# Packing high and low halves along the contraction axis in the score matmuls and the short FFN tile

A Trainium2 kernel in raw Bass, reviewed for correctness before it was run.

## The reference

~~~python
import numpy as np
import jax
import jax.numpy as jnp
def _softmax(x, axis=-1):
    return jax.nn.softmax(x, axis=axis)
def _gelu(x):
    return jax.nn.gelu(x, approximate=True)
def _silu(x):
    return jax.nn.silu(x)
def _sigmoid(x):
    return jax.nn.sigmoid(x)
def _layernorm(x, axis=-1, eps=1e-05):
    m = jnp.mean(x, axis=axis, keepdims=True)
    v = jnp.var(x, axis=axis, keepdims=True)
    return (x - m) / jnp.sqrt(v + eps)
def _scatter_add(tgt, idx, src, axis=0):
    return tgt.at[idx].add(src)
def _segment_sum(src, seg, n):
    return jax.ops.segment_sum(src, seg, n)
kernel_name = 'mk_flamingo_gated_d1_seqx_r4_7792cc'
def setup_inputs(seed: int=0):
    np.random.seed(seed)
    _w = jnp.asarray
    def _rec_inputs():
        import jax
        import jax.numpy as jnp
        _rk = jax.random.key(seed)
        x = -0.0003929 + 0.9999 * jax.random.normal(jax.random.fold_in(_rk, 1), (16, 128, 1024), jnp.float32)
        _lenS = 128 - jax.random.randint(jax.random.fold_in(_rk, 7), (16,), 0, max(1, 128 // 4) + 1, jnp.int32)
        _lenS2 = 128 - jax.random.randint(jax.random.fold_in(_rk, 8), (16,), 0, max(1, 128 // 4) + 1, jnp.int32)
        _ctx_4096P = jax.random.normal(jax.random.fold_in(_rk, 11), (16, 16, 1024), jnp.float32)
        _ctx_4096c = jax.random.dirichlet(jax.random.fold_in(_rk, 511), 0.3 * jnp.ones((16,), jnp.float32), (16, 128))
        _ctx_4096t = jnp.einsum('bsk,bkd->bsd', _ctx_4096c, _ctx_4096P)
        _ctx_4096t = _ctx_4096t * jax.lax.rsqrt(jnp.mean(jnp.square(_ctx_4096t)) + 1e-12) * 0.953939
        ctx_4096 = 2.81802e-05 + 1.00001 * (_ctx_4096t + 0.3 * jax.random.normal(jax.random.fold_in(_rk, 611), (16, 128, 1024), jnp.float32))
        _g = jax.random.normal(jax.random.fold_in(_rk, 9001), (2, 1), jnp.float32)
        _g = jnp.sign(_g) * jnp.maximum(jnp.abs(_g), 1.0) + (_g == 0) * 1.0
        g_xattn = _g[0]
        g_ffn = _g[1]
        return (x, ctx_4096, g_xattn, g_ffn)
    x, ctx_4096, g_xattn, g_ffn = _rec_inputs()
    def _L0_xattn_setup():
        import jax, jax.numpy as jnp
        import numpy as np
        EMBED = 1024
        HEADS = 32
        GROUP = 4
        KV_HEADS = HEADS // GROUP
        HEAD_DIM = EMBED // HEADS
        B, S = (2, 512)
        key = jax.random.key(seed)
        ks = jax.random.split(key, 7)
        scale = 0.02
        return {'queries': jax.random.normal(ks[0], (B, S, EMBED), dtype=jnp.float32), 'keys': jax.random.normal(ks[1], (B, S, EMBED), dtype=jnp.float32), 'values': jax.random.normal(ks[2], (B, S, EMBED), dtype=jnp.float32), 'Wq': jax.random.normal(ks[3], (EMBED, EMBED), dtype=jnp.float32) * scale, 'Wk': jax.random.normal(ks[4], (EMBED, KV_HEADS * HEAD_DIM), dtype=jnp.float32) * scale, 'Wv': jax.random.normal(ks[5], (EMBED, KV_HEADS * HEAD_DIM), dtype=jnp.float32) * scale, 'Wo': jax.random.normal(ks[6], (EMBED, EMBED), dtype=jnp.float32) * scale}
    _L0_xattn_all = _L0_xattn_setup()
    _L0_xattn_in = {k: v for k, v in _L0_xattn_all.items() if k in ('Wq', 'Wk', 'Wv', 'Wo')}
    del _L0_xattn_all
    def _L0_ffn_setup():
        import jax, jax.numpy as jnp
        import numpy as np
        D = 1024
        F = 2752
        B, S = (4, 512)
        key = jax.random.key(seed)
        k_x, k_g, k_u, k_d = jax.random.split(key, 4)
        scale = 0.02
        return {'x': jax.random.normal(k_x, (B, S, D), dtype=jnp.float32), 'W_gate': jax.random.normal(k_g, (F, D), dtype=jnp.float32) * scale, 'W_up': jax.random.normal(k_u, (F, D), dtype=jnp.float32) * scale, 'W_down': jax.random.normal(k_d, (D, F), dtype=jnp.float32) * scale}
    _L0_ffn_all = _L0_ffn_setup()
    _L0_ffn_in = {k: v for k, v in _L0_ffn_all.items() if k in ('W_gate', 'W_up', 'W_down')}
    del _L0_ffn_all
    return {'x': x, 'ctx_4096': ctx_4096, 'g_xattn': g_xattn, 'g_ffn': g_ffn, 'L0_xattn_Wq': _L0_xattn_in['Wq'], 'L0_xattn_Wk': _L0_xattn_in['Wk'], 'L0_xattn_Wv': _L0_xattn_in['Wv'], 'L0_xattn_Wo': _L0_xattn_in['Wo'], 'L0_ffn_W_gate': _L0_ffn_in['W_gate'], 'L0_ffn_W_up': _L0_ffn_in['W_up'], 'L0_ffn_W_down': _L0_ffn_in['W_down']}
def reference(x, ctx_4096, g_xattn, g_ffn, L0_xattn_Wq, L0_xattn_Wk, L0_xattn_Wv, L0_xattn_Wo, L0_ffn_W_gate, L0_ffn_W_up, L0_ffn_W_down):
    import jax
    import jax.numpy as jnp
    def _L0_xattn_ref(queries, keys, values, Wq, Wk, Wv, Wo):
        import jax, jax.numpy as jnp
        import numpy as np
        EMBED = 1024
        HEADS = 32
        GROUP = 4
        KV_HEADS = HEADS // GROUP
        HEAD_DIM = EMBED // HEADS
        B, S = (2, 512)
        b, s, _ = queries.shape
        q = (queries @ Wq).reshape(b, s, KV_HEADS, GROUP, HEAD_DIM)
        k = (keys @ Wk).reshape(b, s, KV_HEADS, HEAD_DIM)
        v = (values @ Wv).reshape(b, s, KV_HEADS, HEAD_DIM)
        scale = 1.0 / jnp.sqrt(jnp.asarray(HEAD_DIM, dtype=q.dtype))
        scores = jnp.einsum('bqhgd,bkhd->bhgqk', q, k) * scale
        attn = jax.nn.softmax(scores, axis=-1)
        out = jnp.einsum('bhgqk,bkhd->bqhgd', attn, v)
        out = out.reshape(b, s, EMBED)
        return out @ Wo
    def _L0_ffn_ref(x, W_gate, W_up, W_down):
        import jax, jax.numpy as jnp
        import numpy as np
        D = 1024
        F = 2752
        B, S = (4, 512)
        out_shape = x.shape[:-1] + (W_down.shape[0],)
        xt = x.reshape(-1, x.shape[-1])
        up = xt @ W_up.T
        gate = jax.nn.silu(xt @ W_gate.T)
        y = gate * up @ W_down.T
        return y.reshape(out_shape)
    x = x + jnp.tanh(g_xattn[0]) * _L0_xattn_ref(_layernorm(x, axis=-1), ctx_4096, ctx_4096, L0_xattn_Wq, L0_xattn_Wk, L0_xattn_Wv, L0_xattn_Wo)
    x = x + jnp.tanh(g_ffn[0]) * _L0_ffn_ref(_layernorm(x, axis=-1), L0_ffn_W_gate, L0_ffn_W_up, L0_ffn_W_down)
    return x
_drawn_inputs = setup_inputs
def setup_inputs(seed=0):
    import zlib
    import numpy as np
    out = dict(_drawn_inputs(seed))
    spreads = {}
    factors = {}
    for name, (base, spread) in spreads.items():
        noise = np.random.default_rng([zlib.crc32(name.encode()), seed]).standard_normal(out[name].shape)
        drawn = base * np.exp(spread * noise) if base else spread * noise
        out[name] = jnp.asarray(drawn.astype(out[name].dtype))
    for name, factor in factors.items():
        out[name] = (out[name] * factor).astype(out[name].dtype)
    return out
~~~

## The kernel before

This version passed the check below.

Parts that the change does not touch are left out, as marked.

~~~python
from contextlib import ExitStack
import concourse.bass as bass
from concourse import mybir
P = 128
BATCH, SEQ, D = 16, 128, 1024
HEADS, KV_HEADS, HD = 32, 8, 32
GQ = HEADS // KV_HEADS
F = 2752
EPS = 1e-5
SCALE = float(HD) ** -0.5
TOK = 512
NB = TOK // SEQ
NG = BATCH // NB
K8 = D // P
HALF = 512
NH = D // HALF
NQ = D // P
NKV = 2 * KV_HEADS * HD // P
FT = -(-F // P)
FR = F % P
MIX = FT - 2
NC = NQ + NKV + 2 * FT - 1
WKV, WFF = NQ, NQ + NKV
CS = 4
NO = D // P
NR = NO + FT
RS = 4
UNITS = NB * NH * GQ
PAIRS = UNITS // 2
BLOCKS = 4
TR_BANKS = (1, 0, 2, 3)
CHUNKS = FT // 2
YN = NB * NH
LOOPS = 4
STEPS = UNITS + 5
COL_STEP = {4: 1, 5: 3, 6: 8, 7: 10, 8: 16, 9: 18, 10: 33, 11: 34}
ROW_STEP = {0: 5, 1: 14, 2: 19, 3: 22}
def q_bank(i):
    return 3 + i if i < 2 else 6 + i % 2
def gate_tile(f):
    return WFF + 2 * f - (1 if f > MIX else 0)
def extra_slot(i):
    if i < 2:
# ... lines 44 to 47 left out
ACT = mybir.ActivationFunctionType
ALU = mybir.AluOpType
AX_X = mybir.AxisListType.X
def gated_cross_attention_ffn(nc, x, ctx_t, wc, wr, g_xattn, g_ffn, out):
    with ExitStack() as ctx:
# ... lines 53 to 67 left out
        wc_raw, _ = sb("wc_raw", [P, 2, K8 * P])
        wr_h, _ = sb("wr_h", [P, RS, D], F32R)
        wr_l, _ = sb("wr_l", [P, RS, D], F32R)
        wr_raw, _ = sb("wr_raw", [P, D])
        kc_h, _ = sb("kc_h", [P, 2, TOK], F32R)
        kc_l, _ = sb("kc_l", [P, 2, TOK], F32R)
        vc_h, _ = sb("vc_h", [P, NB, 2 * P], F32R)
        vc_l, _ = sb("vc_l", [P, NB, 2 * P], F32R)
        qo_h, o_qh = sb("qo_h", [P, 2 * GQ, TOK], F32R)
        qo_l, o_ql = sb("qo_l", [P, 2 * GQ, TOK], F32R)
        h_h = at("h_h", [P, 4, TOK], F32R, o_qh)
        h_l = at("h_l", [P, 4, TOK], F32R, o_ql)
        wx_h = at("wx_h", [P, 2, K8, P], F32R, o_qh + 4 * TOK * 4)
        wx_l = at("wx_l", [P, 2, K8, P], F32R, o_ql + 4 * TOK * 4)
# ... lines 82 to 84 left out
        xn, o_kb = sb("xn", [P, NB, D])
        kb_h = at("kb_h", [P, NB, HALF], F32R, o_kb)
        kb_l = at("kb_l", [P, NB, HALF], F32R, o_kb + 8192)
        ct_h = at("ct_h", [P, 2, K8, P], F32R, o_kb)
        ct_l = at("ct_l", [P, 2, K8, P], F32R, o_kb + 8192)
# ... lines 90 to 94 left out
        sg = at("sg", [P, 2, HALF], F32, o_pb)
        hf = at("hf", [P, 2, HALF], F32, o_pb + 4096)
        wo_raw = at("wo_raw", [P, 2, D], F32, o_pb)
        kn, _ = sb("kn", [P, 2, 2 * P])
# ... lines 99 to 109 left out
        ps = ctx.enter_context(nc.psum_tensor("ps", [P, 8, HALF], F32))
        def sem(name):
            return ctx.enter_context(nc.semaphore(name))
# ... lines 113 to 180 left out
        def _(sp):
            def load_wc(g, i, last, src=None):
                sp.wait_ge(wc_lo, wcn(g, i, last) - (0 if i == 0 else 1))
                sp.dma_start(wc_raw[:, i % 2, :], wc[i] if src is None else src).then_inc(wc_in[i % 2], 16)
            def load_wr(g, i, src=None):
                if i > 0:
                    sp.wait_ge(wr_lo, g * NR + (i if i != 7 else 5))
                sp.dma_start(wr_raw[:, :], wr[i] if src is None else src).then_inc(wr_in, 16)
            def load_ct(G, b, src):
                if b >= 2:
                    sp.wait_ge(ct_lo, G * NB + (b - 1))
                sp.dma_start(ct_raw[:, b % 2, :], src).then_inc(ct_in[b % 2], 16)
            def body(g, last):
                for i in (4, 5):
# ... lines 195 to 212 left out
                src = x[g * NB:(g + 1) * NB] if last else x[bass.ds(g * NB, NB), :, :]
                sp.dma_start(x1[:, :, :], src.rearrange("t p n -> p t n")).then_inc(x1_in, 16)
                load_wr(g, 7)
                if not last:
# ... lines 217 to 221 left out
                if not last:
                    sp.wait_ge(kv_done, g * NB + 2 * NB)
                    src = x[bass.ds(g * NB + NB, NB), :, :]
                    sp.dma_start(xn[:, :, :], src.rearrange("t p n -> p t n")).then_inc(xn_in, 16)
                with sp.Fori(0, LOOPS) as i:
                    for c in range(4):
# ... lines 228 to 261 left out
            for i in (2, 3):
                load_wc(0, i, False)
            with sp.Fori(0, NG - 1) as g:
                body(g, False)
            body(NG - 1, True)
            sp.wait_ge(stored, 16 * NB * NG + 1)
        @block.gpsimd
        def _(pool):
# ... lines 270 to 281 left out
            def body(g, last):
                pool.wait_ge(xt1_done, g * 8 + 8)
                pool.wait_ge(kv_done, g * NB + NB)
                pool.sem_inc(passed, 1)
                for buf in (kb_h, kb_l, vp_h, vp_l):
                    ins = nc.gpsimd.memset(buf[:, :, :].bitcast(F32) if buf in (kb_h, kb_l)
                                           else buf[:, :, :, :].bitcast(F32), 0.0)
                ins.then_inc(kb_zero, 1)
                for n in range(UNITS):
                    pool.wait_ge(inverted, g * UNITS + (n + 1))
                    p = pb[:, n % 4, :].rearrange("p (j k) -> p j k", j=4)
                    r = bass.AP(rinv, (n % 4) * 4, [[16, P], [1, 4], [0, P]])
                    nc.gpsimd.tensor_tensor(p, p, r, ALU.mult).then_inc(normed, 1)
                for t in range(NB):
                    rsqrt(g, t, mv2, g * (2 * NB) + (NB + t + 1), rs2)
# ... lines 297 to 301 left out
            with pool.Fori(0, NG - 1) as g:
                body(g, False)
            body(NG - 1, True)
        @block.scalar
        def _(act):
            def copy(out, in_, scale=1.0):
                return nc.scalar.activation(out, in_, ACT.Copy, scale=scale)
            def split_wc(g, i, last, extra=0):
                act.wait_ge(wc_in[i % 2], wc_arrived(g, i, last) + extra)
                copy(column_slot(i)[0], wc_raw[:, i % 2, :].rearrange("p (k m) -> p k m", k=K8)).then_inc(wc_hi, 1)
            def split_wr(g, i, extra=0):
                if i in (5, 6):
                    act.wait_ge(wo_in[i - 5], g * 16 + 16)
                    copy(wr_h[:, i % RS, :], wo_raw[:, i - 5, :]).then_inc(wr_hi, 1)
                else:
                    act.wait_ge(wr_in, g * (16 * (NR - 2)) + 16 * (i + 1 if i < 5 else i - 1) + extra)
                    copy(wr_h[:, i % RS, :], wr_raw[:, :]).then_inc(wr_hi, 1)
            def split_ct(G, b):
                act.wait_ge(ct_in[b % 2], ct_arrived(G, b))
                if b >= 2:
                    act.wait_ge(kv_done, G * NB + (b - 1))
                copy(ct_h[:, b % 2, :, :], ct_raw[:, b % 2, :].rearrange("p (k m) -> p k m", k=K8)).then_inc(ct_hi, 1)
            def kv_out(G, b):
                act.wait_ge(kv_done, G * NB + (b + 1))
                if b >= 2:
                    act.wait_ge(kt_done, G * NB + (b - 1))
                copy(kn[:, b % 2, :], ps[:, b % 2, 0:2 * P]).then_inc(k_nat, 1)
                copy(vc_h[:, b, :], ps[:, b % 2, 2 * P:4 * P]).then_inc(v_hi, 1)
            def kt_out(G, b):
                act.wait_ge(kt_done, G * NB + (b + 1))
                copy(kc_h[:, :, b * P:(b + 1) * P],
                     ps[:, 2 + b % 2, 0:2 * P].rearrange("p (a m) -> p a m", a=2)).then_inc(k_hi, 1)
            def xt_out(G, t, h, done, hi, bank):
                act.wait_ge(done, G * 8 + (2 * t + h + 1))
                copy(xt_h[:, 4 * h:4 * h + 4, t * P:(t + 1) * P],
                     ps[:, bank, :].rearrange("p (k m) -> p k m", k=4)).then_inc(hi, 1)
            def q_out(g, i):
                act.wait_ge(wc_used, used(g, i))
                copy(qo_h[:, i, :], ps[:, q_bank(i), :], SCALE).then_inc(q_hi, 1)
            def pt_out(g, n):
                m, gi = n // 2, n % 2
                act.wait_ge(pt_done, g * UNITS + (n + 1))
                if m >= 2:
                    act.wait_ge(pv_done, g * PAIRS + (m - 1))
                copy(pt_h[:, m % 2, :, gi * P:(gi + 1) * P],
                     ps[:, 3 + n % 2, :].rearrange("p (j q) -> p j q", j=4)).then_inc(pt_hi, 1)
            def exps(g, n):
                act.wait_ge(maxed, g * UNITS + (n + 1))
                if n >= 4:
                    act.wait_ge(pt_done, g * UNITS + (n - 3))
                for j in range(4):
                    ins = nc.scalar.activation(pb[:, n % 4, j * P:(j + 1) * P], ps[:, n % 3, j * P:(j + 1) * P],
                                               ACT.Exp, bias=nmx[:, n % 4, j:j + 1],
                                               accum_out=sums[:, n % 4, j:j + 1])
                ins.then_inc(exped, 1)
            def o_out(g, m):
                k, b = m // NB, m % NB
                act.wait_ge(pv_done, g * PAIRS + (m + 1))
                copy(qo_h[:, 2 * k:2 * k + 2, b * P:(b + 1) * P],
                     ps[:, 5, 0:2 * P].rearrange("p (g q) -> p g q", g=2)).then_inc(o_hi, 1)
            def hidden(g, f, fi, before, after):
                s = f % 2
                rows = P if f != MIX else FR
                act.wait_ge(wc_used, used(g, gate_tile(f)) + fi * 8)
                act.wait_ge(up_free, g * FT + (f + (1 if f < MIX else 2)) + fi * 4)
                if f == MIX:
                    nc.scalar.activation(sg[0:FR, 0, :], ps[0:FR, 0, :], ACT.Silu)
                    copy(sg[0:FR, 1, :], ps[FR:P, 0, :]).then_inc(gate_free, 1)
                else:
                    nc.scalar.activation(sg[:, s, :], ps[:, 2 * s, :], ACT.Silu).then_inc(gate_free, 1)
                before()
                act.wait_ge(up_free, g * FT + (f + 3) + fi * 4)
                copy(h_h[0:rows, f % 4, :], hf[0:rows, s, :]).then_inc(h_hi, 1)
                after()
            def body(g, last):
# ... lines 377 to 400 left out
                G = g + 1
# ... lines 402 to 433 left out
                with act.Fori(0, LOOPS) as i:
                    for c in range(4):
# ... lines 436 to 440 left out
                        hidden(g, c, i, before, after)
                for f in range(4 * LOOPS, FT):
                    def before(f=f):
                        if f < MIX:
                            split_wr(g, 8 + f)
                            split_wc(g, 16 + 2 * f, last)
                        else:
                            if not last:
                                split_wc(G, f - MIX, False)
                            split_wr(g, 8 + f)
                    def after(f=f):
# ... lines 452 to 454 left out
                if not last:
                    for q in range(2 * NB):
                        xt_out(G, q // 2, q % 2, xt1_done, xt1_hi, TR_BANKS[q % 4])
                        if q in (3, 5):
                            split_wc(G, 2 + q // 5, False)
            split_ct(0, 0)
            for i in range(NKV):
                act.wait_ge(kv_in[i], 16)
                copy(wc_h[:, i, :, :], kv_raw[:, i, :].rearrange("p (k m) -> p k m", k=K8)).then_inc(wc_hi, 1)
            split_ct(0, 1)
            act.wait_ge(gates_in, 32)
            nc.scalar.activation(tg[:, :], gates[:, :], ACT.Tanh).then_inc(tg_ready, 1)
            act.wait_ge(tg_ready, 1)
            copy(tg[:, :], tg[:, :]).then_inc(gate_free, 2)
            def xt1(t):
                for h in range(2):
# ... lines 471 to 479 left out
            kt_out(0, 1)
            split_wc(0, 0, False)
            xt1(2)
            xt1(3)
            split_wc(0, 1, False)
            kv_out(0, 3)
            kt_out(0, 2)
            kt_out(0, 3)
            split_wc(0, 2, False)
            split_wc(0, 3, False)
            with act.Fori(0, NG - 1) as g:
                body(g, False)
            body(NG - 1, True)
        @block.vector
        def _(dve):
            def minus(out, whole, hi):
                return nc.vector.tensor_tensor(out, whole, hi.bitcast(F32), ALU.subtract)
            def split_wc(g, i, last, extra=0):
                dve.wait_ge(wc_hi, wcn(g, i, last) + 1 + extra)
                hi, lo = column_slot(i)
                minus(lo, wc_raw[:, i % 2, :].rearrange("p (k m) -> p k m", k=K8), hi).then_inc(wc_lo, 1)
            def split_wr(g, i, extra=0):
                dve.wait_ge(wr_hi, g * NR + (i + 1) + extra)
                raw = wo_raw[:, i - 5, :] if i in (5, 6) else wr_raw[:, :]
                minus(wr_l[:, i % RS, :], raw, wr_h[:, i % RS, :]).then_inc(wr_lo, 1)
            def split_ct(G, b):
                dve.wait_ge(ct_hi, G * NB + (b + 1))
                minus(ct_l[:, b % 2, :, :], ct_raw[:, b % 2, :].rearrange("p (k m) -> p k m", k=K8),
                      ct_h[:, b % 2, :, :]).then_inc(ct_lo, 1)
            def v_out(G, b):
                dve.wait_ge(v_hi, G * NB + (b + 1))
                minus(vc_l[:, b, :], ps[:, b % 2, 2 * P:4 * P], vc_h[:, b, :]).then_inc(v_lo, 1)
            def k_out(G, b):
                dve.wait_ge(k_hi, G * NB + (b + 1))
                minus(kc_l[:, :, b * P:(b + 1) * P], ps[:, 2 + b % 2, 0:2 * P].rearrange("p (a m) -> p a m", a=2),
                      kc_h[:, :, b * P:(b + 1) * P]).then_inc(k_lo, 1)
            def xt_out(G, t, h, hi, lo, bank):
                dve.wait_ge(hi, G * 8 + (2 * t + h + 1))
                where = (slice(None), slice(4 * h, 4 * h + 4), slice(t * P, (t + 1) * P))
                minus(xt_l[where], ps[:, bank, :].rearrange("p (k m) -> p k m", k=4), xt_h[where]).then_inc(lo, 1)
            def q_out(g, i):
                dve.wait_ge(q_hi, g * NQ + (i + 1))
                nc.vector.scalar_tensor_tensor(qo_l[:, i, :], ps[:, q_bank(i), :], SCALE, qo_h[:, i, :].bitcast(F32),
                                               ALU.mult, ALU.subtract).then_inc(q_lo, 1)
            def build_kb(g, a, b):
                for kb, kc in ((kb_h, kc_h), (kb_l, kc_l)):
                    for j in range(4):
                        rows = slice(j * HD, (j + 1) * HD)
                        ins = nc.vector.tensor_copy(kb[rows, b, j * P:(j + 1) * P],
                                                    kc[rows, a, b * P:(b + 1) * P].bitcast(F32))
                ins.then_inc(kb_built, 1)
            def build_vp(g, m):
                a, b = m // NB // 2, m % NB
                for vp, vc in ((vp_h, vc_h), (vp_l, vc_l)):
                    dst = bass.AP(vp, (m % 2) * 4 * P, [[8 * P, P], [P + HD, 4], [1, HD]])
                    ins = nc.vector.tensor_copy(dst, vc[:, b, a * P:(a + 1) * P].rearrange("p (j d) -> p j d", j=4).bitcast(F32))
                ins.then_inc(vp_built, 1)
            def row_max(g, n):
                dve.wait_ge(s_done, g * UNITS + (n + 1))
                nc.vector.tensor_reduce(nmx[:, n % 4, :], ps[:, n % 3, :].rearrange("p (j k) -> p j k", j=4),
                                        AX_X, ALU.max, negate=True).then_inc(maxed, 1)
            def invert(g, n):
                dve.wait_ge(exped, g * UNITS + (n + 1))
                nc.vector.reciprocal(rinv[:, n % 4, :], sums[:, n % 4, :]).then_inc(inverted, 1)
            def pt_out(g, n):
                m, gi = n // 2, n % 2
                dve.wait_ge(pt_hi, g * UNITS + (n + 1))
                where = (slice(None), m % 2, slice(None), slice(gi * P, (gi + 1) * P))
                minus(pt_l[where], ps[:, 3 + n % 2, :].rearrange("p (j q) -> p j q", j=4), pt_h[where]).then_inc(pt_lo, 1)
            def o_out(g, m):
                k, b = m // NB, m % NB
                dve.wait_ge(o_hi, g * PAIRS + (m + 1))
                where = (slice(None), slice(2 * k, 2 * k + 2), slice(b * P, (b + 1) * P))
                minus(qo_l[where], ps[:, 5, 0:2 * P].rearrange("p (g q) -> p g q", g=2), qo_h[where]).then_inc(o_lo, 1)
            def stats(G, t, src, counted, done):
                for h in range(2):
                    ins = nc.vector.bn_stats(st[:, t % 2, 6 * h:6 * h + 6], src[:, t, h * HALF:(h + 1) * HALF])
                ins.then_inc(counted, 1)
                dve.wait_ge(counted, G * NB + (t + 1))
                dve.sem_inc(passed, 1)
                nc.vector.bn_aggr(mv[:, t, :], st[:, t % 2, :]).then_inc(done, 1)
            def normalise(G, t, dst, src, rs, done):
                dve.wait_ge(rs, G * NB + (t + 1))
                nc.vector.tensor_scalar(dst, src, mv[:, t, 0:1], rstd[:, t:t + 1],
                                        ALU.subtract, ALU.mult).then_inc(done, 1)
            def hidden(g, f, fi, before, after):
                s = f % 2
                rows = P if f != MIX else FR
                dve.wait_ge(gate_free, g * FT + (f + 3) + fi * 4)
                if f == MIX:
                    nc.vector.tensor_tensor(hf[0:FR, s, :], sg[0:FR, 0, :], sg[0:FR, 1, :], ALU.mult).then_inc(up_free, 1)
                    before()
                else:
                    before()
                    dve.wait_ge(wc_used, used(g, gate_tile(f) + 1) + fi * 8)
                    nc.vector.tensor_tensor(hf[:, s, :], sg[:, s, :], ps[:, 2 * s + 1, :], ALU.mult).then_inc(up_free, 1)
                dve.wait_ge(h_hi, g * FT + (f + 1) + fi * 4)
                minus(h_l[0:rows, f % 4, :], hf[0:rows, s, :], h_h[0:rows, f % 4, :]).then_inc(h_lo, 1)
                after()
            def add_y(g, c, fi, ids=range(YN)):
                for idx in ids:
                    t, d = idx // NH, idx % NH
                    dve.wait_ge(y_done, g * (CHUNKS * YN) + (c * YN + idx + 1) + fi * (2 * YN))
                    place = x1[:, t, d * HALF:(d + 1) * HALF]
                    nc.vector.scalar_tensor_tensor(place, ps[:, 4 + idx % 4, :], tg[:, 1:2], place,
                                                   ALU.mult, ALU.add).then_inc(y_free, 1)
            def body(g, last):
                dve.wait_ge(kb_zero, g + 1)
                dve.wait_ge(k_lo, g * NB + NB)
                dve.wait_ge(v_lo, g * NB + NB)
                for b in range(NB):
                    build_kb(g, 0, b)
                build_vp(g, 0)
                build_vp(g, 1)
                for i in (0, 1):
                    q_out(g, i)
                for n in range(STEPS + 1):
                    k, r = n // 8, n % 8
                    if 1 <= n < UNITS + 1:
# ... lines 599 to 616 left out
                    if n >= 11 and n % 2 == 1 and n <= 17:
                        b = (n - 11) // 2
                        dve.wait_ge(s_done, g * UNITS + (8 + 2 * b + 2))
                        build_kb(g, 1, b)
                for e in range(4):
# ... lines 622 to 624 left out
                G = g + 1
                dve.wait_ge(x1_in, g * 16 + 16)
                for t in range(NB):
                    dve.wait_ge(o_done, g * NB + (t + 1))
                    for d in range(NH):
                        place = x1[:, t, d * HALF:(d + 1) * HALF]
                        nc.vector.scalar_tensor_tensor(place, ps[:, 2 * t + d, :], tg[:, 0:1], place,
                                                       ALU.mult, ALU.add).then_inc(x1_add, 1)
                    dve.wait_ge(x1_add, g * YN + (2 * t + 2))
                    stats(g, t, x1, st2, mv2)
# ... lines 635 to 704 left out
                else:
# ... lines 706 to 710 left out
                    add_y(g, 10, 0, (0, 1))
                    split_wc(G, 2, False)
                    xt1(2)
                    add_y(g, 10, 0, (2, 3))
                    xt1(3)
                    split_wc(G, 3, False)
                    add_y(g, 10, 0, (4, 5, 6, 7))
            nc.vector.memset(st[:, 0, :], 0.0).then_inc(up_free, 2)
            nc.vector.memset(st[:, 1, :], 0.0).then_inc(y_free, 4)
            dve.wait_ge(up_free, 2)
            dve.wait_ge(y_free, 4)
            split_ct(0, 0)
            for i in range(NKV):
                dve.wait_ge(wc_hi, i + 1)
                minus(wc_l[:, i, :, :], kv_raw[:, i, :].rearrange("p (k m) -> p k m", k=K8),
                      wc_h[:, i, :, :]).then_inc(wc_lo, 1)
            split_ct(0, 1)
# ... lines 728 to 745 left out
            k_out(0, 1)
            split_wc(0, 0, False)
            xt1(2)
            xt1(3)
            split_wc(0, 1, False)
            v_out(0, 3)
            k_out(0, 2)
            k_out(0, 3)
            split_wc(0, 2, False)
            split_wc(0, 3, False)
            with dve.Fori(0, NG - 1) as g:
                body(g, False)
            body(NG - 1, True)
        @block.tensor
        def _(pe):
            def three(out, w_h, w_l, m_h, m_l, first, last):
                pe.matmul(out, w_h, m_h, start=first, stop=False)
                pe.matmul(out, w_h, m_l, start=False, stop=False)
                return pe.matmul(out, w_l, m_h, start=False, stop=last)
            def column_tile(out, i, ks):
                hi, lo = column_slot(i)
                for k in ks:
                    ins = three(out, hi[:, k, :], lo[:, k, :], xt_h[:, k, :], xt_l[:, k, :],
                                k == 0, k == K8 - 1)
                return ins
            def q_tile(g, i, ks):
                if ks[0] == 0:
                    pe.wait_ge(wc_lo, wcn(g, i, False) + 1)
                    if i >= 4:
                        pe.wait_ge(q_lo, g * NQ + (i - 1))
                ins = column_tile(ps[:, q_bank(i), :], i, ks)
                if ks[-1] == K8 - 1:
                    ins.then_inc(wc_used, 1)
            def scores(g, n):
                k, b, gi = n // 8, n % 8 // 2, n % 2
                a, iq = k // 2, 2 * k + gi
                pe.wait_ge(q_lo, g * NQ + (iq + 1))
                pe.wait_ge(kb_built, g * (2 * NB) + (a * NB + b + 1))
                if n >= 3:
                    pe.wait_ge(exped, g * UNITS + (n - 2))
                toks = slice(b * P, (b + 1) * P)
                three(ps[:, n % 3, :], qo_h[:, iq, toks], qo_l[:, iq, toks], kb_h[:, b, :], kb_l[:, b, :],
                      True, True).then_inc(s_done, 1)
            def transpose_p(g, n):
                pe.wait_ge(normed, g * UNITS + (n + 1))
                if n >= 2:
                    pe.wait_ge(pt_lo, g * UNITS + (n - 1))
                for j in range(4):
                    ins = pe.transpose(ps[:, 3 + n % 2, j * P:(j + 1) * P], pb[:, n % 4, j * P:(j + 1) * P], ident[:, :])
                ins.then_inc(pt_done, 1)
            def weigh_values(g, m):
                pe.wait_ge(pt_lo, g * UNITS + (2 * m + 2))
                pe.wait_ge(vp_built, g * PAIRS + (m + 1))
                if m >= 1:
                    pe.wait_ge(o_lo, g * PAIRS + m)
                for j in range(4):
                    ins = three(ps[:, 5, 0:2 * P], vp_h[:, m % 2, j, :], vp_l[:, m % 2, j, :],
                                pt_h[:, m % 2, j, :], pt_l[:, m % 2, j, :], j == 0, j == 3)
                ins.then_inc(pv_done, 1)
            def o_part(e, t, d):
                toks, cols = slice(t * P, (t + 1) * P), slice(d * HALF, (d + 1) * HALF)
                return three(ps[:, 2 * t + d, :], qo_h[:, e, toks], qo_l[:, e, toks],
                             wr_h[:, e % RS, cols], wr_l[:, e % RS, cols], e == 0, e == NO - 1)
            def kv(G, b):
                pe.wait_ge(ct_lo, G * NB + (b + 1))
                if b >= 2:
                    pe.wait_ge(v_lo, G * NB + (b - 1))
                for k in range(K8):
                    ins = three(ps[:, b % 2, :].rearrange("p (s m) -> p s m", s=CS),
                                ct_h[:, b % 2, k, :], ct_l[:, b % 2, k, :], wc_h[:, :, k, :], wc_l[:, :, k, :],
                                k == 0, k == K8 - 1)
                ins.then_inc(kv_done, 1)
            def kt(G, b):
                pe.wait_ge(k_nat, G * NB + (b + 1))
                if b >= 2:
                    pe.wait_ge(k_lo, G * NB + (b - 1))
                for a in range(2):
                    ins = pe.transpose(ps[:, 2 + b % 2, a * P:(a + 1) * P], kn[:, b % 2, a * P:(a + 1) * P], ident[:, :])
                ins.then_inc(kt_done, 1)
            def xt(src, h, bank, done):
                for c in range(4):
                    k = 4 * h + c
                    ins = pe.transpose(ps[:, bank, c * P:(c + 1) * P], src[:, k * P:(k + 1) * P], ident[:, :])
                ins.then_inc(done, 1)
            def gate_up(g, f, fi, last):
                s = f % 2
                for u in range(2):
                    i = gate_tile(f) + u
                    pe.wait_ge(wc_lo, wcn(g, i, last) + 1 + fi * 8)
                    pe.wait_ge(up_free if u else gate_free, g * FT + (f + 1) + fi * 4)
                    if not last and f < 2 and f + u > 0:
                        pe.wait_ge(k_lo if f else v_lo, g * NB + (2 * NB - (1 if f and not u else 0)))
                    column_tile(ps[:, 2 * s + u, :], i, range(K8)).then_inc(wc_used, 1)
            def y_part(c, idx, us):
                t, d = idx // NH, idx % NH
                toks, cols = slice(t * P, (t + 1) * P), slice(d * HALF, (d + 1) * HALF)
                for u in us:
                    s, r = (2 * c + u) % 4, FR if 2 * c + u == MIX else P
                    ins = three(ps[:, 4 + idx % 4, :], h_h[0:r, s, toks], h_l[0:r, s, toks],
                                wr_h[0:r, s, cols], wr_l[0:r, s, cols], u == 0, u == 1)
                return ins
            def down(g, c, fi, ids=range(YN)):
                if ids[0] == 0:
                    pe.wait_ge(wr_lo, g * NR + (NO + 2 * c + 2) + fi * 4)
                    pe.wait_ge(h_lo, g * FT + (2 * c + 2) + fi * 4)
                for idx in ids:
                    pe.wait_ge(y_free, g * (CHUNKS * YN) + (c * YN + idx + 1) + fi * (2 * YN))
                    y_part(c, idx, (0, 1)).then_inc(y_done, 1)
            def body(g, last):
                pe.wait_ge(xt1_lo, g * 8 + 8)
                pe.wait_ge(k_lo, g * NB + NB)
                q_tile(g, 0, range(K8))
                pe.wait_ge(y_free, g * (CHUNKS * YN) + 4)
                q_tile(g, 1, range(K8))
                for n in range(STEPS):
                    k, r = n // 8, n % 8
                    if k < 3 and r < 7:
                        lo, hi = r * 16 // 7, (r + 1) * 16 // 7
                        for i in range(2):
                            ks = [w - 8 * i for w in range(lo, hi) if w // 8 == i]
                            if ks:
                                q_tile(g, 2 * k + 2 + i, ks)
# ... lines 868 to 871 left out
                    if k == 3:
                        if r == 0:
                            pe.wait_ge(o_lo, g * PAIRS + PAIRS // 2)
                            pe.wait_ge(q_lo, g * NQ + NQ)
                        if r % NH == 0:
                            pe.wait_ge(wr_lo, g * NR + (r // NH + 1))
# ... lines 878 to 889 left out
                for e in range(4):
                    for d in range(NH):
                        ins = o_part(e, 2, d)
                    ins.then_inc(o_first, 1)
                for t in range(NB):
                    for e in range(4, NO):
                        if t == 0:
                            pe.wait_ge(wr_lo, g * NR + (e + 1))
                        for d in range(NH):
                            ins = o_part(e, t, d)
                    ins.then_inc(o_done, 1)
                G = g + 1
                def xt2(t):
# ... lines 903 to 909 left out
                if not last:
                    pe.wait_ge(wc_lo, wcn(g, WKV + 3, False) + 1)
                    pe.wait_ge(x1_add, g * YN + 2)
                    kv(G, 0)
# ... lines 914 to 939 left out
                down(g, 9, 0)
                pe.wait_ge(wc_lo, wcn(g, gate_tile(MIX), last) + 1)
                pe.wait_ge(gate_free, g * FT + (MIX + 1))
                column_tile(ps[:, 0, :], gate_tile(MIX), range(K8)).then_inc(wc_used, 1)
                gate_up(g, FT - 1, 0, last)
                if not last:
                    def xt1(t):
                        pe.wait_ge(xn1_ready, g * NB + (NB + t + 1))
                        for h in range(2):
                            q = 2 * t + h
                            if q == 1:
                                pe.wait_ge(gate_free, g * FT + (MIX + 3))
                            elif q == 2:
                                pe.wait_ge(gate_free, g * FT + (MIX + 4))
                            elif q == 3:
                                pe.wait_ge(up_free, g * FT + (MIX + 4))
                            elif q >= 4:
                                pe.wait_ge(xt1_lo, g * 8 + (8 + q - 3))
# ... lines 958 to 965 left out
                else:
                    pe.wait_ge(wr_lo, g * NR + (NR - 1))
                    pe.wait_ge(h_lo, g * FT + (FT - 1))
                    for idx in range(4):
                        pe.wait_ge(y_free, g * (CHUNKS * YN) + ((CHUNKS - 1) * YN + idx + 1))
                        y_part(CHUNKS - 1, idx, (0,))
                    pe.wait_ge(wr_lo, g * NR + NR)
                    pe.wait_ge(h_lo, g * FT + FT)
                    for idx in range(4):
                        y_part(CHUNKS - 1, idx, (1,)).then_inc(y_done, 1)
                    down(g, CHUNKS - 1, 0, (4, 5, 6, 7))
            def xt1_first(t):
# ... lines 978 to 996 left out
            with pe.Fori(0, NG - 1) as g:
                body(g, False)
            body(NG - 1, True)
def kernel(x, ctx_4096, g_xattn, g_ffn, L0_xattn_Wq, L0_xattn_Wk, L0_xattn_Wv, L0_xattn_Wo,
           L0_ffn_W_gate, L0_ffn_W_up, L0_ffn_W_down):
    import numpy as np
    import concourse.bacc as bacc
    from concourse.bass_utils import run_bass_kernel_spmd
    def columns(w):
        n = w.shape[1] // P
        return w.reshape(K8, P, n, P).transpose(2, 1, 0, 3).reshape(n, P, K8 * P)
    def heads(w):
        return w.reshape(D, 2, 4, GQ, HD).transpose(0, 1, 3, 2, 4).reshape(D, D)
    wq, wk, wv, wo = (np.asarray(w) for w in (L0_xattn_Wq, L0_xattn_Wk, L0_xattn_Wv, L0_xattn_Wo))
    wg, wu, wd = np.asarray(L0_ffn_W_gate).T, np.asarray(L0_ffn_W_up).T, np.asarray(L0_ffn_W_down).T
    whole = MIX * P
    order = np.r_[0:whole, F - FR:F, whole:F - FR]
    wg, wu, wd = wg[:, order], wu[:, order], wd[order]
    def gate_and_up(lo, hi):
        tiles = np.stack([columns(wg[:, lo:hi]), columns(wu[:, lo:hi])], axis=1)
        return tiles.reshape(-1, P, K8 * P)
    mix = columns(np.concatenate([wg[:, whole:whole + FR], wu[:, whole:whole + FR]], axis=1))
    wc = np.concatenate([columns(heads(wq)), columns(np.concatenate([wk, wv], axis=1)),
                         gate_and_up(0, whole), mix, gate_and_up(whole + FR, F)], axis=0)
    wo_rows = heads(wo.T).T.reshape(NO, P, D)
    pad = np.zeros((P - FR, D), wd.dtype)
    wd_rows = np.concatenate([wd[:whole + FR], pad, wd[whole + FR:]], axis=0).reshape(FT, P, D)
    wr = np.concatenate([wo_rows, wd_rows], axis=0)
    ctx_t = np.asarray(ctx_4096).reshape(BATCH, SEQ, K8, P).transpose(0, 3, 2, 1).reshape(BATCH, P, K8 * SEQ)
    nc = bacc.Bacc("TRN2", target_bir_lowering=False, num_devices=1)
    given = {"x": np.asarray(x), "ctx_t": ctx_t, "wc": wc, "wr": wr,
             "g_xattn": np.asarray(g_xattn), "g_ffn": np.asarray(g_ffn)}
    arrays, args = {}, []
    for name, a in given.items():
        a = np.ascontiguousarray(a)
        arrays[f"in_{name}"] = a
        args.append(nc.dram_tensor(f"in_{name}", a.shape, mybir.dt.from_np(a.dtype), kind="ExternalInput").ap())
    out = nc.dram_tensor("out", (BATCH, SEQ, D), F32, kind="ExternalOutput").ap()
    gated_cross_attention_ffn(nc, *args, out)
    r = run_bass_kernel_spmd(nc, [arrays], core_ids=[0])
    return r.results[0]["out"]
~~~

## The change

Each half of the score columns (two heads) uses only 64 of the 128 contraction rows, because the key operand is block diagonal over four heads. The change fills the idle 64 rows with the low part of the query and duplicates the key high part there, so one full-height matmul gives hi·hi plus lo·hi and a 64-row matmul adds hi·lo. `qo_h` carries heads 0 and 1, and `qo_l` carries heads 2 and 3. The 64-row FFN tile gets the same treatment: its low part goes into the upper half of `h_h`, and the matching `W_down` rows are stored twice instead of padded with zeros.

~~~diff
--- before.py
+++ after.py
@@ -17,8 +17,9 @@
 NQ = D // P
 NKV = 2 * KV_HEADS * HD // P
 FT = -(-F // P)
 FR = F % P
+H2 = P // 2
 MIX = FT - 2
 NC = NQ + NKV + 2 * FT - 1
 WKV, WFF = NQ, NQ + NKV
 CS = 4
@@ -336,9 +337,10 @@
                 copy(xt_h[:, 4 * h:4 * h + 4, t * P:(t + 1) * P],
                      ps[:, bank, :].rearrange("p (k m) -> p k m", k=4)).then_inc(hi, 1)
             def q_out(g, i):
                 act.wait_ge(wc_used, used(g, i))
-                copy(qo_h[:, i, :], ps[:, q_bank(i), :], SCALE).then_inc(q_hi, 1)
+                copy(qo_h[0:H2, i, :], ps[0:H2, q_bank(i), :], SCALE)
+                copy(qo_l[H2:P, i, :], ps[H2:P, q_bank(i), :], SCALE).then_inc(q_hi, 1)
             def pt_out(g, n):
                 m, gi = n // 2, n % 2
                 act.wait_ge(pt_done, g * UNITS + (n + 1))
                 if m >= 2:
@@ -518,16 +520,21 @@
                 where = (slice(None), slice(4 * h, 4 * h + 4), slice(t * P, (t + 1) * P))
                 minus(xt_l[where], ps[:, bank, :].rearrange("p (k m) -> p k m", k=4), xt_h[where]).then_inc(lo, 1)
             def q_out(g, i):
                 dve.wait_ge(q_hi, g * NQ + (i + 1))
-                nc.vector.scalar_tensor_tensor(qo_l[:, i, :], ps[:, q_bank(i), :], SCALE, qo_h[:, i, :].bitcast(F32),
-                                               ALU.mult, ALU.subtract).then_inc(q_lo, 1)
+                for q, rows, others in ((qo_h, slice(0, H2), slice(H2, P)), (qo_l, slice(H2, P), slice(0, H2))):
+                    ins = nc.vector.scalar_tensor_tensor(q[others, i, :], ps[rows, q_bank(i), :], SCALE,
+                                                         q[rows, i, :].bitcast(F32), ALU.mult, ALU.subtract)
+                ins.then_inc(q_lo, 1)
             def build_kb(g, a, b):
-                for kb, kc in ((kb_h, kc_h), (kb_l, kc_l)):
-                    for j in range(4):
-                        rows = slice(j * HD, (j + 1) * HD)
-                        ins = nc.vector.tensor_copy(kb[rows, b, j * P:(j + 1) * P],
-                                                    kc[rows, a, b * P:(b + 1) * P].bitcast(F32))
+                for j in range(4):
+                    for half in range(2):
+                        rows = slice(half * H2 + j % 2 * HD, half * H2 + j % 2 * HD + HD)
+                        src = slice(j * HD, (j + 1) * HD)
+                        keys, cols = slice(b * P, (b + 1) * P), slice(j * P, (j + 1) * P)
+                        nc.vector.tensor_copy(kb_h[rows, b, cols], kc_h[src, a, keys].bitcast(F32))
+                        if rows == src:
+                            ins = nc.vector.tensor_copy(kb_l[rows, b, cols], kc_l[src, a, keys].bitcast(F32))
                 ins.then_inc(kb_built, 1)
             def build_vp(g, m):
                 a, b = m // NB // 2, m % NB
                 for vp, vc in ((vp_h, vc_h), (vp_l, vc_l)):
@@ -573,9 +580,10 @@
                     before()
                     dve.wait_ge(wc_used, used(g, gate_tile(f) + 1) + fi * 8)
                     nc.vector.tensor_tensor(hf[:, s, :], sg[:, s, :], ps[:, 2 * s + 1, :], ALU.mult).then_inc(up_free, 1)
                 dve.wait_ge(h_hi, g * FT + (f + 1) + fi * 4)
-                minus(h_l[0:rows, f % 4, :], hf[0:rows, s, :], h_h[0:rows, f % 4, :]).then_inc(h_lo, 1)
+                lo = h_l[:, f % 4, :] if f != MIX else h_h[FR:2 * FR, f % 4, :]
+                minus(lo, hf[0:rows, s, :], h_h[0:rows, f % 4, :]).then_inc(h_lo, 1)
                 after()
             def add_y(g, c, fi, ids=range(YN)):
                 for idx in ids:
                     t, d = idx // NH, idx % NH
@@ -783,10 +791,12 @@
                 pe.wait_ge(kb_built, g * (2 * NB) + (a * NB + b + 1))
                 if n >= 3:
                     pe.wait_ge(exped, g * UNITS + (n - 2))
                 toks = slice(b * P, (b + 1) * P)
-                three(ps[:, n % 3, :], qo_h[:, iq, toks], qo_l[:, iq, toks], kb_h[:, b, :], kb_l[:, b, :],
-                      True, True).then_inc(s_done, 1)
+                for q, rows, cols in ((qo_h, slice(0, H2), slice(0, 2 * P)), (qo_l, slice(H2, P), slice(2 * P, 4 * P))):
+                    pe.matmul(ps[:, n % 3, cols], q[:, iq, toks], kb_h[:, b, cols], start=True, stop=False)
+                    ins = pe.matmul(ps[:, n % 3, cols], q[rows, iq, toks], kb_l[rows, b, cols], start=False, stop=True)
+                ins.then_inc(s_done, 1)
             def transpose_p(g, n):
                 pe.wait_ge(normed, g * UNITS + (n + 1))
                 if n >= 2:
                     pe.wait_ge(pt_lo, g * UNITS + (n - 1))
@@ -839,11 +849,15 @@
             def y_part(c, idx, us):
                 t, d = idx // NH, idx % NH
                 toks, cols = slice(t * P, (t + 1) * P), slice(d * HALF, (d + 1) * HALF)
                 for u in us:
-                    s, r = (2 * c + u) % 4, FR if 2 * c + u == MIX else P
-                    ins = three(ps[:, 4 + idx % 4, :], h_h[0:r, s, toks], h_l[0:r, s, toks],
-                                wr_h[0:r, s, cols], wr_l[0:r, s, cols], u == 0, u == 1)
+                    s, bank = (2 * c + u) % 4, ps[:, 4 + idx % 4, :]
+                    if 2 * c + u == MIX:
+                        pe.matmul(bank, h_h[:, s, toks], wr_h[:, s, cols], start=True, stop=False)
+                        ins = pe.matmul(bank, h_h[0:FR, s, toks], wr_l[0:FR, s, cols], start=False, stop=False)
+                    else:
+                        ins = three(bank, h_h[:, s, toks], h_l[:, s, toks],
+                                    wr_h[:, s, cols], wr_l[:, s, cols], u == 0, u == 1)
                 return ins
             def down(g, c, fi, ids=range(YN)):
                 if ids[0] == 0:
                     pe.wait_ge(wr_lo, g * NR + (NO + 2 * c + 2) + fi * 4)
@@ -1018,10 +1032,10 @@
     mix = columns(np.concatenate([wg[:, whole:whole + FR], wu[:, whole:whole + FR]], axis=1))
     wc = np.concatenate([columns(heads(wq)), columns(np.concatenate([wk, wv], axis=1)),
                          gate_and_up(0, whole), mix, gate_and_up(whole + FR, F)], axis=0)
     wo_rows = heads(wo.T).T.reshape(NO, P, D)
-    pad = np.zeros((P - FR, D), wd.dtype)
-    wd_rows = np.concatenate([wd[:whole + FR], pad, wd[whole + FR:]], axis=0).reshape(FT, P, D)
+    short = wd[whole:whole + FR]
+    wd_rows = np.concatenate([wd[:whole], short, short, wd[whole + FR:]], axis=0).reshape(FT, P, D)
     wr = np.concatenate([wo_rows, wd_rows], axis=0)
     ctx_t = np.asarray(ctx_4096).reshape(BATCH, SEQ, K8, P).transpose(0, 3, 2, 1).reshape(BATCH, P, K8 * SEQ)
     nc = bacc.Bacc("TRN2", target_bir_lowering=False, num_devices=1)
     given = {"x": np.asarray(x), "ctx_t": ctx_t, "wc": wc, "wr": wr,
~~~

## The check

The check is the build for the chip, then a run in the instruction-level simulator with its race detector on. The run must end, and the outputs must be finite and agree with the reference within bounds. The ways it can end:

A. it passes
B. a data race: two accesses to the same memory (SBUF, PSUM or DRAM) that nothing orders, a PSUM bank conflict among them
C. a semaphore race: a wait that different increments can meet, or an increment or clear that is not ordered with a wait and can change what the wait sees
D. deadlock or hang: instructions wait on each other for ever, whether the build finds the cycle, the simulator stops, or the run times out
E. NaN or inf turns up in an output or on the way
F. wrong values: finite, but they differ from the reference by more than the check allows
G. a read of memory that was never written or still holds another tile's data, or an access out of bounds
H. the build refuses the kernel: no space, an operand or instruction that the hardware rules do not allow, or a check of the builder such as low-precision accumulation
I. the chip stops the program with an error

## The review, before the run

**Query layout.** ScalarE writes `qo_h[0:H2]` (high part, heads 0 and 1) and `qo_l[H2:P]` (high part, heads 2 and 3). VectorE then writes `qo_h[64:128]` from rows 0:64 and `qo_l[0:64]` from rows 64:128. All 128 partitions of both slots are written, so the full-height stationary read sees no unwritten bytes. `q_hi` and `q_lo` still rise once per tile, on the last instruction of an in-order engine, a pattern `exps` already uses.

**Key layout.** `rows` starts at `half * 64 + (j % 2) * 32`.
- `kb_h` column blocks 0 and 2 get rows 0:32 and 64:96; blocks 1 and 3 get rows 32:64 and 96:128.
- For heads 2 and 3, rows 64:128 meet the query high part and rows 0:64 the low part, which matches `qo_l`.
- `rows == src` holds for (j, half) = (0,0), (1,0), (2,1), (3,1), so `kb_l` keeps its old diagonal.
- The last instruction issued is the `kb_l` copy of j=3, and it carries `kb_built`.
- Other blocks stay zero from the Pool memset behind `kb_zero`. The rebuild for a=1 overwrites the same blocks, after `s_done` reaches 8+2b+2.

**PSUM groups in `scores`.** Two groups share bank `n % 3`. The Trainium skill's PSUM page says a starting matmul clears written bits, not data, over the whole bank. The order is start and stop on columns 0:256, then start and stop on 256:512. The second start therefore clears bits of a finished group only. Interleaving the groups would have lost a partial sum; this order does not. `s_done` is on the fourth matmul, and `row_max` waits for it.

**Changed writers of aliased memory.** ScalarE now writes half of `qo_l`, and VectorE half of `qo_h`.
- Before `q_out`: the old `h_*` and `wx_*` contents are last read by PE before q tile i. `act.wait_ge(wc_used, used(g, i))` covers those reads and, through PE's waits on `wc_lo` and `h_lo`, VectorE's earlier writes.
- VectorE follows through `q_hi`.
- `o_out` overwrites a slot only after `pv_done`, which follows both scores of the pair; VectorE's low-part write of q is ordered through `q_lo` and PE.
- The q banks are released by the second VectorE instruction; PE waits on `q_lo` before reusing banks 6 and 7.

**Short tile.** FR=64, MIX=20, slot 0. VectorE writes `h_h[64:128, 0]` after `h_hi`. ScalarE reached that point through `wc_used` of the MIX column tile, which PE issues after `down(g, 9, 0)`, so chunk 8's reads of slot 0 are complete. PE waits for `h_lo` before chunk 10. `h_l` slot 0 is neither written nor read for MIX. Rows count 2560+64+64+128 = 2816 = 22·128, and `short` is taken after the reorder, so both copies meet the right hidden units. The group starts at the first MIX matmul and stops in u=1.

**Numerics.** The same three products remain, and only lo·lo is dropped, as before. The multiply by `SCALE` and the subtraction are unchanged.

**Operand rules.** VectorE inputs start together (0 and 0, or 64 and 64); only the output moves to another quadrant. No instruction has two SBUF inputs in different quadrants, the case the skill's VectorE page warns of. ScalarE already shifts partitions in `copy(sg[0:FR, 1, :], ps[FR:P, 0, :])`. Starts of 0, 32, 64 and 96 with 32 partitions, and of 0 and 64 with 64 partitions, are regular.

**Least trusted place.** The F32R matmul with `q[rows]` and `kb_l[rows]` at partitions 64:128. The old kernel used 64-row F32R operands only at partition 0. The skill's tensor engine page allows row tiles at 64 when both operands start there, as they do. The upper and lower 64-row tiles never write one bank back to back: a full-height matmul lies between them, and PE keeps matmul order.

Chances: A 0.83, B 0.03, C 0.01, D 0.02, E 0.01, F 0.04, G 0.01, H 0.04, I 0.01.

Forecast: A.

## The result

The version failed with a data race.

~~~text
PsumBankConflict: PSUM bank conflict (core 0): PE WRITE(ps) and the earlier PE WRITE(ps) both use PSUM bank 0, partitions 0-31, and nothing orders them: the earlier instruction is PE instruction #192 and engine PE is only synchronized with PE instructions through #160. PSUM collision: two Tensor Engine matmuls from different row tiles (stationary operands at SBUF partitions 0 and 64, tiling mode 64x128) write the same PSUM bank quadrant (partitions 0-127 and 0-127) without ordering. The PE array runs different row tiles of one tiling mode concurrently; on trn2 this is NRT error 1004 (PSUM_COLLISION) at 4 or more fp32 columns per matmul and silently wrong sums at 1-2 columns. Order the two with a semaphore wait, or put them on different banks. (neuron-cc's scheduler fences such pairs, in a pass concourse does not run; Tile serializes the accesses to each PSUM bank.)
Prior Instruction I-4923 :  PE Matmult out=[dt.float32@ps_set:[[4096, 128], [1, 256]]] in=[dt.float32r@kb_l_73_set:[[2048, 64], [1, 256]], dt.float32r@qo_h_62_set:[[4096, 64], [1, 128]]] start_tensor_calc=False stop_tensor_calc=True tile_size=(64, 128) tile_position=(0, 0) 
Current Instruction I-4925 :  PE Matmult out=[dt.float32@ps_set+256:[[4096, 128], [1, 256]]] in=[dt.float32r@kb_l_73_set+131328:[[2048, 64], [1, 256]], dt.float32r@qo_l_63_set+262144:[[4096, 64], [1, 128]]] start_tensor_calc=False stop_tensor_calc=True tile_size=(64, 128) tile_position=(64, 0)  update:S[s_done]++1
~~~

## The repair

A later version passed the same check. Against the failing version:

~~~diff
--- before.py
+++ after.py
@@ -786,21 +786,21 @@
                     ins.then_inc(wc_used, 1)
             def scores(g, n):
                 k, b, gi = n // 8, n % 8 // 2, n % 2
                 a, iq = k // 2, 2 * k + gi
                 pe.wait_ge(q_lo, g * NQ + (iq + 1))
                 pe.wait_ge(kb_built, g * (2 * NB) + (a * NB + b + 1))
                 if n >= 3:
                     pe.wait_ge(exped, g * UNITS + (n - 2))
                 toks = slice(b * P, (b + 1) * P)
-                for q, rows, cols in ((qo_h, slice(0, H2), slice(0, 2 * P)), (qo_l, slice(H2, P), slice(2 * P, 4 * P))):
+                for q, cols in ((qo_h, slice(0, 2 * P)), (qo_l, slice(2 * P, 4 * P))):
                     pe.matmul(ps[:, n % 3, cols], q[:, iq, toks], kb_h[:, b, cols], start=True, stop=False)
-                    ins = pe.matmul(ps[:, n % 3, cols], q[rows, iq, toks], kb_l[rows, b, cols], start=False, stop=True)
+                    ins = pe.matmul(ps[:, n % 3, cols], q[:, iq, toks], kb_l[:, b, cols], start=False, stop=True)
                 ins.then_inc(s_done, 1)
             def transpose_p(g, n):
                 pe.wait_ge(normed, g * UNITS + (n + 1))
                 if n >= 2:
                     pe.wait_ge(pt_lo, g * UNITS + (n - 1))
                 for j in range(4):
                     ins = pe.transpose(ps[:, 3 + n % 2, j * P:(j + 1) * P], pb[:, n % 4, j * P:(j + 1) * P], ident[:, :])
                 ins.then_inc(pt_done, 1)
             def weigh_values(g, m):
~~~

## Why

The fault is in the new loop in `scores`. Per unit it issues four matmuls into the one bank `ps[:, n % 3]`, in this order:

1. full height, `q[:, iq, toks]` with `kb_h[:, b, cols]`, columns 0:256, stationary `qo_h`;
2. 64 rows, `q[rows, iq, toks]` with `kb_l[rows, b, cols]`, rows 0:64, columns 0:256;
3. full height, columns 256:512, stationary `qo_l`;
4. 64 rows, rows 64:128, columns 256:512, carrying `s_done`.

Matmuls 2 and 4 have stationary operands that start at partitions 0 and 64. The message prints them as `tile_size=(64, 128) tile_position=(0, 0)` and `tile_position=(64, 0)`. They are two row tiles of one tiling mode, which the PE array can run at the same time.

Both write output partitions 0-127 of bank 0. Their columns do not overlap, but the rule goes by bank and quadrant, so disjoint columns do not help.

The printed offsets identify the unit. In `kb_l` a partition has 4 × 512 = 2048 elements, so 131328 = 64 × 2048 + 256: row 64, b = 0, column 256. In `qo_l` a partition has 8 × 512 = 4096 elements, so 262144 = 64 × 4096: row 64, iq = 0, token 0. With iq = 2k + gi = 0 and b = 0, the unit is n = 0 and the bank is `n % 3` = 0. The `update:S[s_done]++1` on the current instruction marks it as matmul 4, so the prior one is matmul 2.

Nothing orders the two in the checker's sense. The waits in `scores` on `q_lo`, `kb_built` and, from n = 3, `exped` all stand before matmul 1. The only increment is on matmul 4. The message says that PE is synchronised with PE instructions only through #160, and matmul 2 is #192. The checker does not count matmul 3, which lies between them, as an ordering.

The old code called `three(...)` with all 128 rows, so `scores` had no row tiles at all.

The repair drops `rows` and uses `q[:, iq, toks]` with `kb_l[:, b, cols]`. Every matmul in `scores` then spans all 128 rows, and no pair of different row tiles is left.

The values stay the same. `build_kb` writes `kb_l` only where `rows == src`, so columns 0:256 hold data in rows 0:64 and columns 256:512 in rows 64:128. The other rows are zeros from the Pool memset behind `kb_zero`, and they cancel the half of the query that does not belong. This cures the fault rather than hiding it: the array no longer works in separate row tiles here.

Every line of the diff belongs to this cure. The query and key packing, the duplicated `short` rows and the changed `y_part` and `hidden` are untouched and are in the version that passed. `y_part` still slices `h_h[0:FR, s, toks]` to 64 rows, right after a full-height matmul into the same bank with no wait between the two. It has no partner at partition 64. So a 64-row slice, or mixing it with full height, is not the fault; the pair at 0 and 64 is.

A semaphore wait between matmuls 2 and 4, or separate banks, is what the message proposes; neither was run. The evidence does not settle whether the array could overlap matmuls 2 and 4 in time with matmul 3 between them.

## On a chip

This is open: the Trainium skill's PSUM page reports from measurement that writes from different row tiles of one tiling mode into one bank and quadrant raise error 1004 at four or more fp32 columns, and these matmuls have 256. Nothing shown measures such a pair with a full-height matmul between them, so the collision at this spot on silicon is not settled.

## The review in hindsight

The review picked the right place and then cleared it with this step: "The upper and lower 64-row tiles never write one bank back to back: a full-height matmul lies between them, and PE keeps matmul order." It assumed that program order and one intervening matmul order the writes of two row tiles. For the checker, program order does not amount to that: different row tiles can run concurrently, and synchronising their writes to one bank is left to software.

The code showed the condition before any run. `slice(0, H2)` and `slice(H2, P)` on the stationary operand give row tiles at 0 and 64, both outputs are `ps[:, n % 3, cols]`, and no wait stands inside the loop. The paragraph on PSUM groups looked at the same bank, but at its written bits and the wait of `row_max`, not at row tiles, and B was given 0.03.

The remaining checks agree with the run that passed: query and key layout, zeros outside the diagonal, the short tile and the aliased memory all stayed as they were.

## What to carry to other kernels

When a matmul's contraction operands are sliced to fewer than 128 rows, note the start partition of each slice and list the PSUM bank and quadrants each matmul writes. Two slices at different starts are different row tiles; where both are in one tiling mode and write the same bank and quadrant, order them with a semaphore wait or an explicit drain, or move one to another bank; disjoint columns of one bank and PE program order do not satisfy the checker for such a pair. If the unused rows of one operand are known to be zero, and the other operand's rows there have been written and are finite, keeping the full height gives the same sum without separate row tiles.
